# Non-local attention block with softmax, output convolution, batch norm and residual

A Trainium2 kernel in raw Bass, and a series of changes to it. Each change is traced through the code, then its result is given.

The kernel walks over all images in 128-row tiles; each engine runs its own block of steps, unrolled at both ends and held in a `Fori` loop between. For each tile the PE forms scores from high and low parts of theta and phi, the Vector engine takes the row maximum, the Scalar engine applies `Exp`, the Pool scales the rows, and the PE transposes them. The transposed probabilities are split into fp16 high and low parts, summed against g in `ps_y`, convolved into `ps_misc` (the last half goes partly through `ps_scores`) and added to the residual. The sync engine loads inputs, restacks the theta and phi parts and stores results. Two-deep and four-deep rings of SBUF and PSUM buffers carry the pipeline, and only counting semaphores order the engines.

## The inputs

The reference program's inputs, by name, type and shape:

~~~text
x: float32 [8, 128, 32, 32]
L0_conv_w_g: float32 [64, 128]
L0_conv_b_g: float32 [64]
L0_conv_w_theta: float32 [64, 128]
L0_conv_b_theta: float32 [64]
L0_conv_w_phi: float32 [64, 128]
L0_conv_b_phi: float32 [64]
L0_conv_w_out: float32 [128, 64]
L0_conv_b_out: float32 [128]
L0_conv_bn_gamma: float32 [128]
L0_conv_bn_beta: float32 [128]
L0_conv_bn_mean: float32 [128]
L0_conv_bn_var: float32 [128]
~~~

## The kernel

This version passes the check below.

~~~python
def build_nonlocal_attention(nc, x, w_tp_t, w_g_t, w_out_t, channel_vectors, out):
    from contextlib import ExitStack
    import concourse.bass as bass
    from concourse import mybir
    F32 = mybir.dt.float32
    F32R = mybir.dt.float32r
    F16 = mybir.dt.float16
    ALU = mybir.AluOpType
    ACT = mybir.ActivationFunctionType
    AX = mybir.AxisListType
    B, C, H, W = x.shape
    N = H * W
    CI = w_g_t.shape[1]
    P = 128
    BANK = 512
    EPS = 1e-5
    PROB_SCALE = 2.0 ** 15
    G_TOP = 2.0 ** 14
    G_LEAST = 1e-30
    MT = N // P
    TILES = B * MT
    HALF_TILES = BANK // P
    HALVES = TILES // HALF_TILES
    PER_IMAGE = N // BANK
    STEPS = 2 * MT
    LAG = 4
    FIRST_G_LATER = 3
    STACKS = 6
    PROB_RING = 4
    WARM_UP = 10
    LAST_PIECES = (slice(0, BANK - P), slice(BANK - P, BANK))
    FIRST_ORDER = ((0, 0), (1, 0), (1, 1), (0, 1))
    assert (C, CI, MT, PER_IMAGE, HALF_TILES) == (P, P // 2, 8, 2, 4) and B % 2 == 0
    x_v = x.rearrange("b c h w -> c b (h w)")
    out_v = out.rearrange("b c h w -> c b (h w)")
    with ExitStack() as ctx:
        def sbuf(name, shape, dt):
            return ctx.enter_context(nc.sbuf_tensor(name, shape, dt))
        def psum(name, shape, dt=F32):
            return ctx.enter_context(nc.psum_tensor(name, shape, dt))
        def sem(name):
            return ctx.enter_context(nc.semaphore(name))
        w_tp = sbuf("w_tp", [P, 4 * CI], F32)
        wg = sbuf("wg", [P, CI], F32)
        w_tp_hi = sbuf("w_tp_hi", [P, P], F32R)
        w_tp_lo = sbuf("w_tp_lo", [P, P], F32R)
        wout = sbuf("wout", [P, C + 1], F32)
        vec = sbuf("vec", [P, 8], F32)
        ident = sbuf("ident", [P, P], F32)
        warm = sbuf("warm", [P, P], F32)
        table_probe = sbuf("table_probe", [P, 1], F32)
        bn = sbuf("bn", [P, 8], F32)
        BIAS_TP, BIAS_TT, BIAS_PP, B_OUT, GAMMA, BETA, MEAN, VAR = (vec[:, i:i + 1] for i in range(8))
        VAR_EPS, STD, RSTD, INV, MEAN_INV, BETA_SHIFT, BIAS_SUM, SHIFT = (bn[:, i:i + 1] for i in range(8))
        x_in = [sbuf(f"x_in{i}", [P, N], F32) for i in range(2)]
        x_hi = sbuf("x_hi", [P, N], F32R)
        x_lo = sbuf("x_lo", [P, N], F32R)
        qk = sbuf("qk", [P, N], F32)
        hi = sbuf("hi", [P, N], F32R)
        lo = sbuf("lo", [P, N], F32R)
        theta_hl = [sbuf(f"theta_hl{i}", [P, N], F32R) for i in range(2)]
        phi_hh = [sbuf(f"phi_hh{i}", [P, N], F32R) for i in range(2)]
        phi_ll = [sbuf(f"phi_ll{i}", [P, N], F32R) for i in range(2)]
        g_channels = sbuf("g_channels", [P, BANK], F32)
        g_raw = sbuf("g_raw", [P, MT, CI], F32)
        g_scaled = sbuf("g_scaled", [P, MT, CI], F32)
        g_parts = [sbuf(f"g_parts{i}", [P, MT, 2 * CI], F16) for i in range(2)]
        g_peak = sbuf("g_peak", [P, 2], F32)
        g_peak_all = sbuf("g_peak_all", [P, 2], F32)
        g_unit = sbuf("g_unit", [P, 2], F32)
        g_factor = sbuf("g_factor", [P, 2], F32)
        y_unit = sbuf("y_unit", [P, 2], F32)
        resid = [sbuf(f"resid{i}", [P, N], F32) for i in range(2)]
        probs = [sbuf(f"probs{i}", [P, N], F32) for i in range(PROB_RING)]
        neg_max = sbuf("neg_max", [P, STEPS], F32)
        row_sum = sbuf("row_sum", [P, STEPS], F32)
        inv_sum = sbuf("inv_sum", [P, STEPS], F32)
        pt_hi = [sbuf(f"pt_hi{i}", [P, MT, BANK], F16) for i in range(2)]
        pt_lo = [sbuf(f"pt_lo{i}", [P, MT, BANK], F16) for i in range(2)]
        y_norm = sbuf("y_norm", [P, BANK], F32)
        ps_scores = [psum(f"ps_scores{i}", [P, N]) for i in range(2)]
        ps_flip = [psum(f"ps_flip{i}", [P, BANK]) for i in range(2)]
        ps_y = psum("ps_y", [P, BANK])
        ps_misc = psum("ps_misc", [P, BANK])
        w_tp_in = sem("w_tp_in")
        w_g_in = sem("w_g_in")
        w_out_in = sem("w_out_in")
        vectors_in = sem("vectors_in")
        x_arrived = [[sem(f"x_arrived{i}{c}") for c in range(PER_IMAGE)] for i in range(2)]
        stacked = [sem(f"stacked{i}") for i in range(2)]
        stored = [sem(f"stored{i}") for i in range(2)]
        ident_zero = sem("ident_zero")
        ident_ready = sem("ident_ready")
        warm_ready = sem("warm_ready")
        bn_step = sem("bn_step")
        bn_std = sem("bn_std")
        g_bias_ready = sem("g_bias_ready")
        shift_ready = sem("shift_ready")
        first_proj = sem("first_proj")
        first_hi = sem("first_hi")
        first_lo = sem("first_lo")
        w_hi_ready = sem("w_hi_ready")
        w_lo_ready = sem("w_lo_ready")
        x_hi_ready = sem("x_hi_ready")
        x_lo_ready = sem("x_lo_ready")
        proj_ready = sem("proj_ready")
        proj_out = sem("proj_out")
        hi_ready = sem("hi_ready")
        lo_ready = sem("lo_ready")
        g_ready = sem("g_ready")
        g_channels_out = sem("g_channels_out")
        g_flipped = sem("g_flipped")
        g_out = sem("g_out")
        g_peak_ready = sem("g_peak_ready")
        g_peak_everywhere = sem("g_peak_everywhere")
        g_unit_ready = sem("g_unit_ready")
        g_factor_ready = sem("g_factor_ready")
        g_hi_ready = sem("g_hi_ready")
        g_scaled_ready = sem("g_scaled_ready")
        g_split = sem("g_split")
        resid_ready = sem("resid_ready")
        scores_ready = sem("scores_ready")
        max_ready = sem("max_ready")
        probs_ready = sem("probs_ready")
        flipped = sem("flipped")
        pt_hi_ready = sem("pt_hi_ready")
        pt_lo_ready = sem("pt_lo_ready")
        y_ready = sem("y_ready")
        inv_sum_ready = sem("inv_sum_ready")
        probs_scaled = sem("probs_scaled")
        y_unit_ready = sem("y_unit_ready")
        y_scaled = sem("y_scaled")
        conv_ready = sem("conv_ready")
        result_ready = sem("result_ready")
        block = ctx.enter_context(nc.Block())
        def tile_at(it, k):
            return it * STEPS + k
        def half_at(it, k):
            return it * (STEPS // HALF_TILES) + k // HALF_TILES
        def image_at(it, k):
            return it * (STEPS // MT) + k // MT
        def exists(index, count):
            return not isinstance(index, int) or 0 <= index < count
        def wait(eng, semaphore, value):
            if not isinstance(value, int) or value > 0:
                eng.wait_ge(semaphore, value)
        def tile_is(it, k, t):
            return isinstance(it, int) and tile_at(it, k) == t
        def is_first(image):
            return isinstance(image, int) and image == 0
        def g_step(image, j):
            return j + FIRST_G_LATER if is_first(image) else j
        def run_steps(eng, step, head=MT):
            turns = (TILES - head - MT) // STEPS
            for k in range(head):
                step(0, k)
            with eng.Fori(0, turns) as it:
                for k in range(head, head + STEPS):
                    step(it, k)
            for k in range(head, TILES - turns * STEPS + LAG):
                step(turns, k)
        @block.sync
        def _(sp):
            def load_x(b, r):
                for c in range(PER_IMAGE):
                    cols = slice(c * BANK, (c + 1) * BANK)
                    src = x_v[:, b, cols] if isinstance(b, int) else x_v[:, bass.ds(b, 1), cols]
                    sp.dma_start(x_in[r][:, cols], src).then_inc(x_arrived[r][c], 16)
            load_x(0, 0)
            sp.dma_start(wg[:, :], w_g_t).then_inc(w_g_in, 16)
            sp.dma_start(wout[0:CI, :], w_out_t).then_inc(w_out_in, 16)
            sp.dma_start(wout[CI:P, :], w_out_t).then_inc(w_out_in, 16)
            load_x(1, 1)
            def store(it, k):
                h = half_at(it, k)
                if not exists(h, HALVES):
                    return
                part = (k // HALF_TILES) % PER_IMAGE
                ring = (k // MT) % 2
                sp.wait_ge(result_ready, h + 1)
                cols = slice(part * BANK, (part + 1) * BANK)
                dst = out_v[:, image_at(it, k), cols] if isinstance(h, int) else \
                    out_v[:, bass.ds(image_at(it, k), 1), cols]
                sp.dma_start(dst, resid[ring][:, cols]).then_inc(stored[ring], 16)
            def restack(target, to, source, start, r):
                sp.dma_start(target[to:to + CI, :].bitcast(F32),
                             source[start:start + CI, :].bitcast(F32)).then_inc(stacked[r], 16)
            def image(it, k):
                b, r = image_at(it, k), (k // MT) % 2
                store(it, k - 2 * MT + HALF_TILES)
                if exists(b + 2, B):
                    sp.wait_ge(g_ready, b + 1)
                    sp.wait_ge(resid_ready, b + 1)
                    load_x(b + 2, r)
                if exists(b + 1, B):
                    sp.wait_ge(hi_ready, b + 1)
                    restack(theta_hl[1 - r], 0, hi, 0, 1 - r)
                    restack(phi_hh[1 - r], 0, hi, CI, 1 - r)
                    restack(phi_hh[1 - r], CI, hi, CI, 1 - r)
                store(it, k - MT)
                if exists(b + 1, B):
                    sp.wait_ge(lo_ready, 2 * b + 2)
                    restack(theta_hl[1 - r], CI, lo, 0, 1 - r)
                    restack(phi_ll[1 - r], 0, lo, CI, 1 - r)
                    restack(phi_ll[1 - r], CI, lo, CI, 1 - r)
            image(0, 0)
            image(0, MT)
            with sp.Fori(1, B // 2 - 1) as it:
                image(it, 0)
                image(it, MT)
            image(B // 2 - 1, 0)
            image(B // 2 - 1, MT)
            store(B // 2, -2 * MT + HALF_TILES)
            store(B // 2, -MT)
            for n, piece in enumerate(LAST_PIECES):
                sp.wait_ge(result_ready, HALVES + n)
                cols = slice(N - BANK + piece.start, N - BANK + piece.stop)
                sp.dma_start(out_v[:, B - 1, cols], resid[1][:, cols]).then_inc(stored[1], 16)
            sp.wait_ge(stored[0], 16 * HALVES // 2)
            sp.wait_ge(stored[1], 16 * (HALVES // 2 + 1))
        @block.gpsimd
        def _(pool):
            nc.gpsimd.memset(ident[:, :], 0.0).then_inc(ident_zero, 1)
            pool.wait_ge(ident_zero, 1)
            nc.gpsimd.affine_select(out=ident[:, :], in_=ident[:, :], compare_op=ALU.not_equal, fill=1.0,
                                    base=0, pattern=[[-1, P]], channel_multiplier=1).then_inc(ident_ready, 1)
            level = pool.alloc_register("level")
            def hold(semaphore, value):
                if not isinstance(value, int):
                    pool.reg_mov(level, value)
                    pool.wait_ge(ident_ready, 1)
                    pool.wait_ge(semaphore, level)
                elif value > 0:
                    pool.wait_ge(semaphore, value)
            def step(it, k):
                b, j, r = image_at(it, k), k % MT, k // MT % 2
                t = tile_at(it, k - 1)
                if exists(t, TILES):
                    p = probs[(k - 1) % PROB_RING]
                    at = (k - 1) % STEPS
                    hold(inv_sum_ready, t + 1)
                    nc.gpsimd.tensor_scalar(out=p[:, :], in0=p[:, :], scalar1=inv_sum[:, at:at + 1],
                                            scalar2=1.0, op0=ALU.mult, op1=ALU.mult).then_inc(probs_scaled, 1)
                if tile_is(it, k, 1):
                    spread_peak(0, 0)
                if j == g_step(b, 0) and exists(b, B):
                    hold(g_factor_ready, b + 1)
                    nc.gpsimd.tensor_scalar(out=g_parts[r][:, :, 0:CI], in0=g_raw[:, :, :],
                                            scalar1=g_factor[:, r:r + 1], scalar2=1.0,
                                            op0=ALU.mult, op1=ALU.mult).then_inc(g_hi_ready, 1)
                    nc.gpsimd.tensor_scalar(out=g_scaled[:, :, :], in0=g_raw[:, :, :],
                                            scalar1=g_factor[:, r:r + 1], scalar2=1.0,
                                            op0=ALU.mult, op1=ALU.mult).then_inc(g_scaled_ready, 1)
                if j == g_step(b, 1) and exists(b, B):
                    hold(g_hi_ready, b + 1)
                    hold(g_scaled_ready, b + 1)
                    nc.gpsimd.tensor_tensor(g_parts[r][:, :, CI:2 * CI], g_scaled[:, :, :],
                                            g_parts[r][:, :, 0:CI], ALU.subtract).then_inc(g_split, 1)
                if j == 2 and exists(b + 1, B):
                    hold(proj_out, 2 * b + 2)
                    if exists(b - 1, B) or not isinstance(b, int):
                        hold(stacked[r], it * 16 * STACKS + 16 * STACKS * ((k // MT + 1) // 2))
                    nc.gpsimd.tensor_scalar(out=hi[:, :], in0=qk[:, :], scalar1=1.0, scalar2=0.0,
                                            op0=ALU.mult, op1=ALU.add).then_inc(hi_ready, 1)
                if j in (3, 4) and exists(b + 1, B):
                    cols = slice((j - 3) * BANK, (j - 2) * BANK)
                    hold(hi_ready, b + 1)
                    nc.gpsimd.tensor_tensor(lo[:, cols], qk[:, cols], hi[:, cols].bitcast(F32),
                                            ALU.subtract).then_inc(lo_ready, 1)
                if j == 5 and exists(b + 2, B):
                    hold(g_ready, b + 2)
                    split_x(it * 16 + 16 * (k // STEPS + 2), r, 0)
                if j in (6, 7) and exists(b + 2, B):
                    split_x(b + 2, r, j - 5)
                if j == 1 and exists(b, B):
                    hold(shift_ready, 1)
                    for c in range(PER_IMAGE):
                        hold(x_arrived[r][c], it * 16 + 16 * (k // STEPS + 1))
                    hold(stored[r], it * 16 * PER_IMAGE + 16 * PER_IMAGE * (k // STEPS))
                    nc.gpsimd.tensor_scalar(out=resid[r][:, :], in0=x_in[r][:, :], scalar1=SHIFT, scalar2=1.0,
                                            op0=ALU.add, op1=ALU.mult).then_inc(resid_ready, 1)
                if j == 7 and exists(b + 1, B):
                    spread_peak(b + 1, 1 - r)
            def split_x(count, r, part):
                if part == 0:
                    for c in range(PER_IMAGE):
                        hold(x_arrived[r][c], count)
                    nc.gpsimd.tensor_scalar(out=x_hi[:, :], in0=x_in[r][:, :], scalar1=1.0, scalar2=0.0,
                                            op0=ALU.mult, op1=ALU.add).then_inc(x_hi_ready, 1)
                else:
                    cols = slice((part - 1) * BANK, part * BANK)
                    hold(x_hi_ready, count)
                    nc.gpsimd.tensor_tensor(x_lo[:, cols], x_in[r][:, cols], x_hi[:, cols].bitcast(F32),
                                            ALU.subtract).then_inc(x_lo_ready, 1)
            def spread_peak(b, r):
                hold(g_peak_ready, b + 1)
                nc.gpsimd.partition_all_reduce(g_peak_all[:, r:r + 1], g_peak[:, r:r + 1], P,
                                               bass.bass_isa.ReduceOp.max).then_inc(g_peak_everywhere, 1)
            theta_phi = w_tp[:, CI:3 * CI]
            pool.wait_ge(w_tp_in, 16)
            nc.gpsimd.tensor_scalar(out=w_tp_hi[:, :], in0=theta_phi, scalar1=1.0, scalar2=0.0,
                                    op0=ALU.mult, op1=ALU.add).then_inc(w_hi_ready, 1)
            pool.wait_ge(w_hi_ready, 1)
            nc.gpsimd.tensor_tensor(w_tp_lo[:, :], theta_phi, w_tp_hi[:, :].bitcast(F32),
                                    ALU.subtract).then_inc(w_lo_ready, 1)
            split_x(16, 1, 0)
            split_x(1, 1, 1)
            split_x(1, 1, 2)
            run_steps(pool, step, head=STEPS)
        @block.scalar
        def _(act):
            def evacuate_g(b, source, target):
                wait(act, g_split, b)
                nc.scalar.activation(target, source, ACT.Copy).then_inc(g_out, 1)
            def scale_y(h, r, source, cols):
                act.wait_ge(y_ready, h + 1)
                nc.scalar.activation(y_norm[:, cols], source, ACT.Copy,
                                     scale=y_unit[:, r:r + 1]).then_inc(y_scaled, 1)
            act.dma_start(w_tp[:, :], w_tp_t).then_inc(w_tp_in, 16)
            act.dma_start(vec[:, :], channel_vectors).then_inc(vectors_in, 16)
            act.wait_ge(bn_step, 1)
            nc.scalar.activation(STD, VAR_EPS, ACT.Sqrt).then_inc(bn_std, 1)
            act.wait_ge(bn_std, 1)
            nc.scalar.activation(table_probe[:, :], STD, ACT.Exp)
            for n, (is_phi, c) in enumerate(FIRST_ORDER):
                cols = slice(c * BANK, (c + 1) * BANK)
                target, bias = ((theta_hl[0], BIAS_TT), (phi_hh[0], BIAS_PP))[is_phi]
                act.wait_ge(first_proj, n + 1)
                nc.scalar.activation(target[:, cols], ps_scores[1 - is_phi][:, cols], ACT.Identity,
                                     bias=bias).then_inc(first_hi, 1)
            act.wait_ge(g_ready, 1)
            evacuate_g(0, ps_flip[0][:, :], g_raw[:, :, :].rearrange("p t c -> p (t c)"))
            def step(it, k):
                image, j = image_at(it, k), k % MT
                if j in (1, 2) and exists(image + 1, B):
                    c = j - 1
                    act.wait_ge(proj_ready, 2 * image + c + 1)
                    wait(act, lo_ready, 2 * image)
                    nc.scalar.activation(qk[:, c * BANK:(c + 1) * BANK], ps_misc[:, :], ACT.Identity,
                                         bias=BIAS_TP).then_inc(proj_out, 1)
                h = half_at(it, k - 10)
                if j % HALF_TILES == 2 and exists(h, HALVES - 2):
                    act.wait_ge(y_unit_ready, image_at(it, k - 10) + 1)
                    scale_y(h, (k - 10) // MT % 2, ps_y[:, :], slice(0, BANK))
                if tile_is(it, k, TILES + 1):
                    scale_y(HALVES - 2, 1, ps_y[:, :], slice(0, BANK))
                if j == 4 and exists(image + 1, B):
                    act.wait_ge(g_ready, image + 2)
                    nc.scalar.activation(g_channels[:, :], ps_misc[:, :], ACT.Copy).then_inc(g_channels_out, 1)
                if j == 5 and exists(image + 1, B):
                    act.wait_ge(g_flipped, image + 1)
                    evacuate_g(image + 1, ps_misc[:, :].rearrange("p (a c i) -> p a c i", c=PER_IMAGE, i=CI),
                               g_raw[:, :, :].rearrange("p (c a) i -> p a c i", c=PER_IMAGE))
                t = tile_at(it, k - 2)
                if exists(t, TILES):
                    slot, ring = (k - 2) % HALF_TILES, (k - 2) // HALF_TILES % 2
                    if slot == 0:
                        wait(act, y_ready, half_at(it, k - 2) - 1)
                    for c in range(2):
                        act.wait_ge(flipped, 2 * t + c + 1)
                        nc.scalar.activation(
                            pt_hi[ring][:, c * HALF_TILES:(c + 1) * HALF_TILES, slot * P:(slot + 1) * P],
                            ps_flip[c][:, :].rearrange("p (a n) -> p a n", n=P),
                            ACT.Copy, scale=PROB_SCALE).then_inc(pt_hi_ready, 1)
                t = tile_at(it, k)
                if exists(t, TILES):
                    act.wait_ge(max_ready, t + 1)
                    wait(act, flipped, 2 * (t - PROB_RING) + 2)
                    nc.scalar.activation(probs[k % PROB_RING][:, :], ps_scores[k % 2][:, :], ACT.Exp,
                                         bias=neg_max[:, k % STEPS:k % STEPS + 1],
                                         accum_out=row_sum[:, k % STEPS:k % STEPS + 1]).then_inc(probs_ready, 1)
            run_steps(act, step)
            act.wait_ge(conv_ready, HALVES - 1)
            scale_y(HALVES - 1, 1, ps_y[:, LAST_PIECES[0]], LAST_PIECES[0])
            scale_y(HALVES, 1, ps_scores[0][:, 0:P], LAST_PIECES[1])
        @block.vector
        def _(dve):
            nc.vector.memset(warm[:, :], 0.0).then_inc(warm_ready, 1)
            dve.wait_ge(vectors_in, 16)
            nc.vector.tensor_scalar(out=VAR_EPS, in0=VAR, scalar1=EPS, scalar2=None,
                                    op0=ALU.add).then_inc(bn_step, 1)
            dve.wait_ge(bn_std, 1)
            nc.vector.reciprocal(RSTD, STD).then_inc(bn_step, 1)
            dve.wait_ge(bn_step, 2)
            nc.vector.tensor_tensor(INV, GAMMA, RSTD, ALU.mult).then_inc(bn_step, 1)
            dve.wait_ge(bn_step, 3)
            nc.vector.tensor_tensor(MEAN_INV, MEAN, INV, ALU.mult).then_inc(bn_step, 1)
            dve.wait_ge(bn_step, 4)
            nc.vector.tensor_tensor(BETA_SHIFT, BETA, MEAN_INV, ALU.subtract).then_inc(bn_step, 1)
            for n, (is_phi, c) in enumerate(FIRST_ORDER):
                cols = slice(c * BANK, (c + 1) * BANK)
                high, target, bias, rows = ((theta_hl[0], theta_hl[0], BIAS_TT, slice(CI, P)),
                                            (phi_hh[0], phi_ll[0], BIAS_PP, slice(0, P)))[is_phi]
                dve.wait_ge(first_hi, n + 1)
                nc.vector.scalar_tensor_tensor(out=target[rows, cols], in0=ps_scores[1 - is_phi][rows, cols],
                                               scalar=bias[rows, :], in1=high[rows, cols].bitcast(F32),
                                               op0=ALU.add, op1=ALU.subtract).then_inc(first_lo, 1)
            def peak_of_g(b, r):
                dve.wait_ge(g_out, b + 1)
                wait(dve, g_peak_everywhere, b - 1)
                nc.vector.tensor_reduce(out=g_peak[:, r:r + 1], in_=g_raw[:, :, :], op=ALU.max, axis=AX.XY,
                                        apply_absolute_value=True).then_inc(g_peak_ready, 1)
            def row_maximum(t, k):
                dve.wait_ge(scores_ready, t + 1)
                nc.vector.tensor_reduce(out=neg_max[:, k % STEPS:k % STEPS + 1], in_=ps_scores[k % 2][:, :],
                                        op=ALU.max, axis=AX.X, negate=True).then_inc(max_ready, 1)
            def add_residual(h, target, source):
                dve.wait_ge(conv_ready, h + 1)
                nc.vector.scalar_tensor_tensor(out=target, in0=source, scalar=INV, in1=target,
                                               op0=ALU.mult, op1=ALU.add).then_inc(result_ready, 1)
            row_maximum(0, 0)
            dve.wait_ge(g_bias_ready, 1)
            nc.vector.tensor_tensor(BIAS_SUM, ps_flip[1][:, 0:1], B_OUT, ALU.add).then_inc(bn_step, 1)
            dve.wait_ge(bn_step, 6)
            nc.vector.scalar_tensor_tensor(out=SHIFT, in0=BIAS_SUM, scalar=INV, in1=BETA_SHIFT,
                                           op0=ALU.mult, op1=ALU.add).then_inc(shift_ready, 1)
            def step(it, k):
                image, j = image_at(it, k), k % MT
                t = tile_at(it, k - 1)
                if exists(t, TILES):
                    at = (k - 1) % STEPS
                    dve.wait_ge(probs_ready, t + 1)
                    nc.vector.reciprocal(inv_sum[:, at:at + 1], row_sum[:, at:at + 1]).then_inc(inv_sum_ready, 1)
                h = half_at(it, k - 11)
                if j % HALF_TILES == 3 and exists(h, HALVES - 2):
                    ring, part = (k - 11) // MT % 2, (k - 11) // HALF_TILES % PER_IMAGE
                    dve.wait_ge(resid_ready, image_at(it, k - 11) + 1)
                    add_residual(h, resid[ring][:, part * BANK:(part + 1) * BANK], ps_misc[:, :])
                if tile_is(it, k, 1):
                    peak_of_g(0, 0)
                if j == 6 and exists(image + 1, B):
                    peak_of_g(image + 1, (k // MT + 1) % 2)
                if j == (2 if is_first(image) else 0) and exists(image, B):
                    r = k // MT % 2
                    dve.wait_ge(g_peak_everywhere, image + 1)
                    nc.vector.tensor_scalar(out=g_unit[:, r:r + 1], in0=g_peak_all[:, r:r + 1],
                                            scalar1=G_LEAST, scalar2=1.0 / G_TOP,
                                            op0=ALU.max, op1=ALU.mult).then_inc(g_unit_ready, 1)
                    dve.wait_ge(g_unit_ready, image + 1)
                    nc.vector.reciprocal(g_factor[:, r:r + 1], g_unit[:, r:r + 1]).then_inc(g_factor_ready, 1)
                    nc.vector.tensor_scalar(out=y_unit[:, r:r + 1], in0=g_unit[:, r:r + 1],
                                            scalar1=1.0 / PROB_SCALE, scalar2=None,
                                            op0=ALU.mult).then_inc(y_unit_ready, 1)
                t = tile_at(it, k - 2)
                if exists(t, TILES):
                    slot, ring = (k - 2) % HALF_TILES, (k - 2) // HALF_TILES % 2
                    for c in range(2):
                        where = (slice(None), slice(c * HALF_TILES, (c + 1) * HALF_TILES),
                                 slice(slot * P, (slot + 1) * P))
                        dve.wait_ge(pt_hi_ready, 2 * t + c + 1)
                        nc.vector.scalar_tensor_tensor(
                            out=pt_lo[ring][where], in0=ps_flip[c][:, :].rearrange("p (a n) -> p a n", n=P),
                            scalar=PROB_SCALE, in1=pt_hi[ring][where],
                            op0=ALU.mult, op1=ALU.subtract).then_inc(pt_lo_ready, 1)
                t = tile_at(it, k + 1)
                if exists(t, TILES):
                    row_maximum(t, k + 1)
            run_steps(dve, step)
            dve.wait_ge(resid_ready, B)
            add_residual(HALVES - 2, resid[1][:, 0:BANK], ps_misc[:, :])
            add_residual(HALVES - 1, resid[1][:, BANK:N - P], ps_scores[1][:, 0:BANK - P])
            add_residual(HALVES, resid[1][:, N - P:N], ps_scores[0][:, BANK:BANK + P])
        @block.tensor
        def _(pe):
            def project(weights, c, r, arrived, target, done):
                pe.wait_ge(x_arrived[r][c], arrived)
                nc.tensor.matmul(target, weights, x_in[r][:, c * BANK:(c + 1) * BANK],
                                 start=True, stop=True).then_inc(done, 1)
            def first_g(tiles):
                for m in tiles:
                    last = nc.tensor.matmul(ps_flip[0][:, m * CI:(m + 1) * CI], x_in[0][:, m * P:(m + 1) * P],
                                            wg[:, :], start=True, stop=True)
                return last
            def scores(t, it, k):
                r, cols = k // MT % 2, slice(k % MT * P, (k % MT + 1) * P)
                if k % MT == 0 and not (isinstance(t, int) and t == 0):
                    pe.wait_ge(stacked[r], it * 16 * STACKS + 16 * STACKS * ((k // MT + 1) // 2))
                if isinstance(t, int) and t < 2:
                    pe.wait_ge(first_lo, (len(FIRST_ORDER) - 1, len(FIRST_ORDER))[t])
                wait(pe, probs_ready, t - 1)
                for n, phi in enumerate((phi_hh[r], phi_ll[r])):
                    for c in range(PER_IMAGE):
                        cc = slice(c * BANK, (c + 1) * BANK)
                        last = nc.tensor.matmul(ps_scores[k % 2][:, cc], theta_hl[r][:, cols], phi[:, cc],
                                                start=(n == 0), stop=(n == 1))
                last.then_inc(scores_ready, 1)
            def weighted_sum(quarters, ring, r, target, to, cols):
                g = g_parts[r]
                for quarter in quarters:
                    for m in (2 * quarter, 2 * quarter + 1):
                        nc.tensor.matmul(target[:, to], g[:, m, :], pt_hi[ring][:, m, cols],
                                         start=(m == 0), stop=False, skip_group_check=True)
                    for side in range(2):
                        m = 2 * quarter + side
                        last = nc.tensor.matmul(target[side * CI:(side + 1) * CI, to], g[:, m, 0:CI],
                                                pt_lo[ring][:, m, cols], start=False, stop=(m >= MT - 2),
                                                skip_group_check=True)
                if quarters[-1] == HALF_TILES - 1:
                    last.then_inc(y_ready, 1)
            def convolve(h, target, cols):
                pe.wait_ge(y_scaled, h + 1)
                nc.tensor.matmul(target, wout[:, 0:C], y_norm[:, cols],
                                 start=True, stop=True).then_inc(conv_ready, 1)
            pe.wait_ge(warm_ready, 1)
            for _ in range(WARM_UP):
                nc.tensor.matmul(ps_y[:, 0:P], warm[:, :], warm[:, :], start=True, stop=True)
            pe.wait_ge(w_tp_in, 16)
            for is_phi, c in FIRST_ORDER:
                project(w_tp[:, 2 * CI * is_phi:2 * CI * (is_phi + 1)], c, 0, 16,
                        ps_scores[1 - is_phi][:, c * BANK:(c + 1) * BANK], first_proj)
            pe.wait_ge(w_g_in, 16)
            first_g(range(MT // 2))
            scores(0, 0, 0)
            first_g(range(MT // 2, MT)).then_inc(g_ready, 1)
            pe.wait_ge(w_out_in, 32)
            nc.tensor.matmul(ps_flip[1][:, 0:1], wout[0:CI, 0:C], wout[0:CI, C:C + 1],
                             start=True, stop=True).then_inc(g_bias_ready, 1)
            pe.wait_ge(ident_ready, 1)
            def step(it, k):
                image, j = image_at(it, k), k % MT
                t = tile_at(it, k - 2)
                if exists(t, TILES):
                    pe.wait_ge(probs_scaled, t + 1)
                    for c in range(2):
                        if isinstance(t, int) and t == 0:
                            pe.wait_ge(*((g_out, 1), (shift_ready, 1))[c])
                        wait(pe, pt_lo_ready, 2 * t + c - 1)
                        for a in range(HALF_TILES):
                            m = c * HALF_TILES + a
                            last = nc.tensor.transpose(ps_flip[c][:, a * P:(a + 1) * P],
                                                       probs[(k - 2) % PROB_RING][:, m * P:(m + 1) * P],
                                                       ident[:, :])
                        last.then_inc(flipped, 1)
                t = tile_at(it, k + 1)
                if exists(t, TILES):
                    scores(t, it, k + 1)
                image, j = image_at(it, k), k % MT
                more = exists(image + 1, B)
                if j in (0, 1) and more:
                    if j == 0:
                        if isinstance(image, int) and image == 0:
                            pe.wait_ge(w_lo_ready, 1)
                        pe.wait_ge(x_lo_ready, 2 * image + 2)
                    else:
                        pe.wait_ge(proj_out, 2 * image + 1)
                    cols = slice(j * BANK, (j + 1) * BANK)
                    for n, (w, xs) in enumerate(((w_tp_hi, x_hi), (w_tp_lo, x_hi), (w_tp_hi, x_lo))):
                        last = nc.tensor.matmul(ps_misc[:, :], w[:, :], xs[:, cols],
                                                start=(n == 0), stop=(n == 2))
                    last.then_inc(proj_ready, 1)
                h = half_at(it, k - 10)
                if j % HALF_TILES == 2 and exists(h, HALVES - 2):
                    if more:
                        pe.wait_ge(*((proj_out, 2 * image + 2) if j == 2 else (g_out, image + 2)))
                    else:
                        wait(pe, result_ready, h)
                    convolve(h, ps_misc[:, :], slice(0, BANK))
                if j == 3 and more:
                    wait(pe, proj_out, 2 * image + 2)
                    wait(pe, result_ready, 2 * image - 1)
                    for c in range(PER_IMAGE):
                        last = nc.tensor.matmul(ps_misc[c * CI:(c + 1) * CI, :], wg[:, :],
                                                x_in[(k // MT + 1) % 2][:, c * BANK:(c + 1) * BANK],
                                                start=True, stop=True, skip_group_check=True)
                    last.then_inc(g_ready, 1)
                if j == 4 and more:
                    pe.wait_ge(g_channels_out, image + 1)
                    for a in range(HALF_TILES):
                        last = nc.tensor.transpose(ps_misc[:, a * P:(a + 1) * P],
                                                   g_channels[:, a * P:(a + 1) * P], ident[:, :])
                    last.then_inc(g_flipped, 1)
                h, quarter = half_at(it, k - 6), (k - 6) % HALF_TILES
                if exists(h, HALVES - 2):
                    if quarter == 0:
                        pe.wait_ge(pt_lo_ready, 2 * HALF_TILES * h + 2 * HALF_TILES)
                        pe.wait_ge(g_split, image_at(it, k - 6) + 1)
                        wait(pe, y_scaled, h)
                    weighted_sum((quarter,), (k - 6) // HALF_TILES % 2, (k - 6) // MT % 2,
                                 ps_y, slice(0, BANK), slice(0, BANK))
                if tile_is(it, k, TILES - 2):
                    pe.wait_ge(pt_lo_ready, 2 * (TILES - HALF_TILES))
                    pe.wait_ge(g_split, B)
                    pe.wait_ge(y_scaled, HALVES - 2)
                for tile, quarters in ((TILES - 2, (0,)), (TILES - 1, (1, 2)), (TILES, (3,))):
                    if tile_is(it, k, tile):
                        weighted_sum(quarters, 0, 1, ps_y, slice(0, BANK), slice(0, BANK))
            run_steps(pe, step)
            whole = tuple(range(HALF_TILES))
            pe.wait_ge(result_ready, HALVES - 2)
            convolve(HALVES - 2, ps_misc[:, :], slice(0, BANK))
            pe.wait_ge(pt_lo_ready, 2 * TILES - 2)
            weighted_sum(whole, 1, 1, ps_y, LAST_PIECES[0], LAST_PIECES[0])
            pe.wait_ge(pt_lo_ready, 2 * TILES)
            pe.wait_ge(probs_ready, TILES)
            weighted_sum(whole, 1, 1, ps_scores[0], slice(0, P), LAST_PIECES[1])
            convolve(HALVES - 1, ps_scores[1][:, 0:BANK - P], LAST_PIECES[0])
            convolve(HALVES, ps_scores[0][:, BANK:BANK + P], LAST_PIECES[1])
def kernel(x, L0_conv_w_g, L0_conv_b_g, L0_conv_w_theta, L0_conv_b_theta, L0_conv_w_phi, L0_conv_b_phi,
           L0_conv_w_out, L0_conv_b_out, L0_conv_bn_gamma, L0_conv_bn_beta, L0_conv_bn_mean, L0_conv_bn_var):
    import concourse.bacc as bacc
    import numpy as np
    from concourse import mybir
    from concourse.bass_utils import run_bass_kernel_spmd
    def rows(*parts):
        return np.ascontiguousarray(np.stack([np.asarray(p) for p in parts], axis=1))
    theta, phi = np.asarray(L0_conv_w_theta), np.asarray(L0_conv_w_phi)
    w_tp_t = np.ascontiguousarray(np.concatenate([theta, theta, phi, phi]).T)
    w_g_t = np.ascontiguousarray(np.asarray(L0_conv_w_g).T)
    w_out_t = np.ascontiguousarray(np.concatenate([np.asarray(L0_conv_w_out).T,
                                                   np.asarray(L0_conv_b_g)[:, None]], axis=1))
    b_theta, b_phi = np.asarray(L0_conv_b_theta), np.asarray(L0_conv_b_phi)
    vectors = rows(np.concatenate([b_theta, b_phi]), np.concatenate([b_theta, b_theta]),
                   np.concatenate([b_phi, b_phi]), L0_conv_b_out, L0_conv_bn_gamma,
                   L0_conv_bn_beta, L0_conv_bn_mean, L0_conv_bn_var)
    arrays = {"x_in_dram": np.ascontiguousarray(x), "w_tp_t_dram": w_tp_t, "w_g_t_dram": w_g_t,
              "w_out_t_dram": w_out_t, "vectors_dram": vectors}
    nc = bacc.Bacc("TRN2", target_bir_lowering=False, num_devices=1)
    args = [nc.dram_tensor(name, a.shape, mybir.dt.from_np(a.dtype), kind="ExternalInput").ap()
            for name, a in arrays.items()]
    shape = arrays["x_in_dram"].shape
    out = nc.dram_tensor("out_dram", shape, mybir.dt.float32, kind="ExternalOutput").ap()
    build_nonlocal_attention(nc, *args, out)
    return run_bass_kernel_spmd(nc, [arrays], core_ids=[0]).results[0]["out_dram"]
~~~

## The check

Each version is built for the chip and then run in the instruction-level simulator with its race detector on. The run must end, and the outputs must be finite and agree with the reference within bounds. A version can fail by a data race (a PSUM bank conflict among them), a semaphore race, a deadlock, NaN or inf, wrong values, a read of memory that it has not written, or a refusal by the build. The simulator fills memory that was never written with NaN and refuses most reads of bytes that still belong to an earlier tile.

## Change 1, to the kernel above

~~~diff
--- before.py
+++ after.py
@@ -148,8 +148,6 @@
             return isinstance(it, int) and tile_at(it, k) == t
         def is_first(image):
             return isinstance(image, int) and image == 0
-        def g_step(image, j):
-            return j + FIRST_G_LATER if is_first(image) else j
         def run_steps(eng, step, head=MT):
             turns = (TILES - head - MT) // STEPS
             for k in range(head):
@@ -243,7 +241,7 @@
                                             scalar2=1.0, op0=ALU.mult, op1=ALU.mult).then_inc(probs_scaled, 1)
                 if tile_is(it, k, 1):
                     spread_peak(0, 0)
-                if j == g_step(b, 0) and exists(b, B):
+                if j == 0 and exists(b, B) and not is_first(b):
                     hold(g_factor_ready, b + 1)
                     nc.gpsimd.tensor_scalar(out=g_parts[r][:, :, 0:CI], in0=g_raw[:, :, :],
                                             scalar1=g_factor[:, r:r + 1], scalar2=1.0,
@@ -251,9 +249,9 @@
                     nc.gpsimd.tensor_scalar(out=g_scaled[:, :, :], in0=g_raw[:, :, :],
                                             scalar1=g_factor[:, r:r + 1], scalar2=1.0,
                                             op0=ALU.mult, op1=ALU.mult).then_inc(g_scaled_ready, 1)
-                if j == g_step(b, 1) and exists(b, B):
+                if j == 1 and exists(b, B) and not is_first(b):
                     hold(g_hi_ready, b + 1)
-                    hold(g_scaled_ready, b + 1)
+                    hold(g_scaled_ready, b)
                     nc.gpsimd.tensor_tensor(g_parts[r][:, :, CI:2 * CI], g_scaled[:, :, :],
                                             g_parts[r][:, :, 0:CI], ALU.subtract).then_inc(g_split, 1)
                 if j == 2 and exists(b + 1, B):
@@ -441,6 +439,16 @@
                     nc.vector.tensor_scalar(out=y_unit[:, r:r + 1], in0=g_unit[:, r:r + 1],
                                             scalar1=1.0 / PROB_SCALE, scalar2=None,
                                             op0=ALU.mult).then_inc(y_unit_ready, 1)
+                if tile_is(it, k, 2):
+                    dve.wait_ge(g_factor_ready, 1)
+                    nc.vector.tensor_scalar(out=g_parts[0][:, :, 0:CI], in0=g_raw[:, :, :],
+                                            scalar1=g_factor[:, 0:1], scalar2=None,
+                                            op0=ALU.mult).then_inc(g_hi_ready, 1)
+                if tile_is(it, k, 3):
+                    dve.wait_ge(g_hi_ready, 1)
+                    nc.vector.scalar_tensor_tensor(out=g_parts[0][:, :, CI:2 * CI], in0=g_raw[:, :, :],
+                                                   scalar=g_factor[:, 0:1], in1=g_parts[0][:, :, 0:CI],
+                                                   op0=ALU.mult, op1=ALU.subtract).then_inc(g_split, 1)
                 t = tile_at(it, k - 2)
                 if exists(t, TILES):
                     slot, ring = (k - 2) % HALF_TILES, (k - 2) // HALF_TILES % 2
~~~

For the first image, the two steps that fill `g_parts[0]` move from the Pool engine to the Vector engine, and the Pool's wait on `g_scaled_ready` drops by one. Two things are to be checked: whether every wait on `g_hi_ready`, `g_scaled_ready` and `g_split` counts the increments it needs from both engines, and whether `g_raw` stays unchanged until the Vector engine's second read of it ends.

`g_hi_ready` takes its first increment from the Vector `tensor_scalar` in step 2, and `g_split` its first from the `scalar_tensor_tensor` in step 3. The Pool skips image 0 through `not is_first(b)`, so up to image b it adds b to `g_hi_ready` and b to `g_scaled_ready`. With the Vector's 1, these meet `hold(g_hi_ready, b + 1)` and `hold(g_scaled_ready, b)` exactly. The Pool's pass for image 1 holds for `g_factor_ready` 2, raised at k = 8, behind steps 2 and 3 in the Vector's FIFO queue, so the Vector's increments come first. `g_split` ends at 1 + (B - 1), which `pe.wait_ge(g_split, B)` needs.

The next writer of `g_raw` is `evacuate_g(image + 1, ...)` at `j == 5` of image 0. There b is 1, and `wait(act, g_split, b)` waits for the increment that the second read itself raises. That read waits only for `g_hi_ready` 1 from its own engine, and step 2 waits for `g_factor_ready` 1, raised a few lines earlier. No circle arises, and both places hold.

Verdict: it passes the check.

Result: the version passed the check.

## Change 2, on top of change 1

~~~diff
--- before.py
+++ after.py
@@ -24,12 +24,11 @@
     PER_IMAGE = N // BANK
     STEPS = 2 * MT
     LAG = 4
-    FIRST_G_LATER = 3
     STACKS = 6
     PROB_RING = 4
-    WARM_UP = 10
+    WARM_UP = 5
     LAST_PIECES = (slice(0, BANK - P), slice(BANK - P, BANK))
-    FIRST_ORDER = ((0, 0), (1, 0), (1, 1), (0, 1))
+    NEEDED_BY_TILE_0 = 3
     assert (C, CI, MT, PER_IMAGE, HALF_TILES) == (P, P // 2, 8, 2, 4) and B % 2 == 0
     x_v = x.rearrange("b c h w -> c b (h w)")
     out_v = out.rearrange("b c h w -> c b (h w)")
@@ -82,6 +81,10 @@
         ps_flip = [psum(f"ps_flip{i}", [P, BANK]) for i in range(2)]
         ps_y = psum("ps_y", [P, BANK])
         ps_misc = psum("ps_misc", [P, BANK])
+        first_order = ((0, slice(0, P), ps_misc[:, 0:P]), (1, slice(0, BANK), ps_scores[0][:, 0:BANK]),
+                       (1, slice(BANK, N), ps_scores[0][:, BANK:N]),
+                       (0, slice(P, BANK), ps_scores[1][:, P:BANK]),
+                       (0, slice(BANK, N), ps_scores[1][:, BANK:N]))
         w_tp_in = sem("w_tp_in")
         w_g_in = sem("w_g_in")
         w_out_in = sem("w_out_in")
@@ -320,11 +323,10 @@
             nc.scalar.activation(STD, VAR_EPS, ACT.Sqrt).then_inc(bn_std, 1)
             act.wait_ge(bn_std, 1)
             nc.scalar.activation(table_probe[:, :], STD, ACT.Exp)
-            for n, (is_phi, c) in enumerate(FIRST_ORDER):
-                cols = slice(c * BANK, (c + 1) * BANK)
+            for n, (is_phi, cols, projected) in enumerate(first_order):
                 target, bias = ((theta_hl[0], BIAS_TT), (phi_hh[0], BIAS_PP))[is_phi]
                 act.wait_ge(first_proj, n + 1)
-                nc.scalar.activation(target[:, cols], ps_scores[1 - is_phi][:, cols], ACT.Identity,
+                nc.scalar.activation(target[:, cols], projected, ACT.Identity,
                                      bias=bias).then_inc(first_hi, 1)
             act.wait_ge(g_ready, 1)
             evacuate_g(0, ps_flip[0][:, :], g_raw[:, :, :].rearrange("p t c -> p (t c)"))
@@ -385,12 +387,11 @@
             nc.vector.tensor_tensor(MEAN_INV, MEAN, INV, ALU.mult).then_inc(bn_step, 1)
             dve.wait_ge(bn_step, 4)
             nc.vector.tensor_tensor(BETA_SHIFT, BETA, MEAN_INV, ALU.subtract).then_inc(bn_step, 1)
-            for n, (is_phi, c) in enumerate(FIRST_ORDER):
-                cols = slice(c * BANK, (c + 1) * BANK)
+            for n, (is_phi, cols, projected) in enumerate(first_order):
                 high, target, bias, rows = ((theta_hl[0], theta_hl[0], BIAS_TT, slice(CI, P)),
                                             (phi_hh[0], phi_ll[0], BIAS_PP, slice(0, P)))[is_phi]
                 dve.wait_ge(first_hi, n + 1)
-                nc.vector.scalar_tensor_tensor(out=target[rows, cols], in0=ps_scores[1 - is_phi][rows, cols],
+                nc.vector.scalar_tensor_tensor(out=target[rows, cols], in0=projected[rows, :],
                                                scalar=bias[rows, :], in1=high[rows, cols].bitcast(F32),
                                                op0=ALU.add, op1=ALU.subtract).then_inc(first_lo, 1)
             def peak_of_g(b, r):
@@ -470,10 +471,6 @@
             add_residual(HALVES, resid[1][:, N - P:N], ps_scores[0][:, BANK:BANK + P])
         @block.tensor
         def _(pe):
-            def project(weights, c, r, arrived, target, done):
-                pe.wait_ge(x_arrived[r][c], arrived)
-                nc.tensor.matmul(target, weights, x_in[r][:, c * BANK:(c + 1) * BANK],
-                                 start=True, stop=True).then_inc(done, 1)
             def first_g(tiles):
                 for m in tiles:
                     last = nc.tensor.matmul(ps_flip[0][:, m * CI:(m + 1) * CI], x_in[0][:, m * P:(m + 1) * P],
@@ -484,7 +481,7 @@
                 if k % MT == 0 and not (isinstance(t, int) and t == 0):
                     pe.wait_ge(stacked[r], it * 16 * STACKS + 16 * STACKS * ((k // MT + 1) // 2))
                 if isinstance(t, int) and t < 2:
-                    pe.wait_ge(first_lo, (len(FIRST_ORDER) - 1, len(FIRST_ORDER))[t])
+                    pe.wait_ge(first_lo, (NEEDED_BY_TILE_0, len(first_order))[t])
                 wait(pe, probs_ready, t - 1)
                 for n, phi in enumerate((phi_hh[r], phi_ll[r])):
                     for c in range(PER_IMAGE):
@@ -513,9 +510,10 @@
             for _ in range(WARM_UP):
                 nc.tensor.matmul(ps_y[:, 0:P], warm[:, :], warm[:, :], start=True, stop=True)
             pe.wait_ge(w_tp_in, 16)
-            for is_phi, c in FIRST_ORDER:
-                project(w_tp[:, 2 * CI * is_phi:2 * CI * (is_phi + 1)], c, 0, 16,
-                        ps_scores[1 - is_phi][:, c * BANK:(c + 1) * BANK], first_proj)
+            for is_phi, cols, projected in first_order:
+                pe.wait_ge(x_arrived[0][cols.start // BANK], 16)
+                nc.tensor.matmul(projected, w_tp[:, 2 * CI * is_phi:2 * CI * (is_phi + 1)],
+                                 x_in[0][:, cols], start=True, stop=True).then_inc(first_proj, 1)
             pe.wait_ge(w_g_in, 16)
             first_g(range(MT // 2))
             scores(0, 0, 0)
~~~

The first projections are cut into five pieces, with theta's first 128 columns going to `ps_misc` and the rest of theta and phi staying in their `ps_scores` buffers, and `WARM_UP` falls to 5. Two things are to be checked: whether `NEEDED_BY_TILE_0` covers every operand of tile 0 and every read of `ps_scores[0]` before `scores` overwrites it, and whether `ps_misc` is fully read before its next write.

Tile 0 reads columns `0:P` of `theta_hl[0]` and all of `phi_hh[0]` and `phi_ll[0]`: pieces 0, 1 and 2 of `first_order`. The Vector engine handles pieces in order and waits for `first_hi` n + 1 before each, so `first_lo` 3 implies both engines are done with these three. Pieces 1 and 2 are the only ones in `ps_scores[0]`, so its readers are finished too. Tile 1 waits for 5, which adds the theta columns from `P` on and the last reads of `ps_scores[1]`.

`ps_misc[:, 0:P]` holds piece 0. Its next write is the image 1 projection at `j == 0` of step 0. The PE issues it after `scores(0, 0, 0)` and `scores(1, 0, 1)`, which waited for `first_lo` 3 and 5, so both reads of piece 0 have ended.

The five pieces lie in five different 512-column banks, so the PE may write a later piece while an earlier one is read. The warm-up touches only `ps_y`, which the first `weighted_sum` restarts with `start=(m == 0)`.

Verdict: it passes the check.

Result: the version passed the check.

## Change 3, to the kernel above

~~~diff
--- before.py
+++ after.py
@@ -27,7 +27,7 @@
     FIRST_G_LATER = 3
     STACKS = 6
     PROB_RING = 4
-    WARM_UP = 10
+    WARM_UP = 3
     LAST_PIECES = (slice(0, BANK - P), slice(BANK - P, BANK))
     FIRST_ORDER = ((0, 0), (1, 0), (1, 1), (0, 1))
     assert (C, CI, MT, PER_IMAGE, HALF_TILES) == (P, P // 2, 8, 2, 4) and B % 2 == 0
@@ -421,11 +421,6 @@
                     at = (k - 1) % STEPS
                     dve.wait_ge(probs_ready, t + 1)
                     nc.vector.reciprocal(inv_sum[:, at:at + 1], row_sum[:, at:at + 1]).then_inc(inv_sum_ready, 1)
-                h = half_at(it, k - 11)
-                if j % HALF_TILES == 3 and exists(h, HALVES - 2):
-                    ring, part = (k - 11) // MT % 2, (k - 11) // HALF_TILES % PER_IMAGE
-                    dve.wait_ge(resid_ready, image_at(it, k - 11) + 1)
-                    add_residual(h, resid[ring][:, part * BANK:(part + 1) * BANK], ps_misc[:, :])
                 if tile_is(it, k, 1):
                     peak_of_g(0, 0)
                 if j == 6 and exists(image + 1, B):
@@ -452,6 +447,11 @@
                             out=pt_lo[ring][where], in0=ps_flip[c][:, :].rearrange("p (a n) -> p a n", n=P),
                             scalar=PROB_SCALE, in1=pt_hi[ring][where],
                             op0=ALU.mult, op1=ALU.subtract).then_inc(pt_lo_ready, 1)
+                h = half_at(it, k - 11)
+                if j % HALF_TILES == 3 and exists(h, HALVES - 2):
+                    ring, part = (k - 11) // MT % 2, (k - 11) // HALF_TILES % PER_IMAGE
+                    dve.wait_ge(resid_ready, image_at(it, k - 11) + 1)
+                    add_residual(h, resid[ring][:, part * BANK:(part + 1) * BANK], ps_misc[:, :])
                 t = tile_at(it, k + 1)
                 if exists(t, TILES):
                     row_maximum(t, k + 1)
~~~

The Vector engine's `add_residual` call moves behind the `pt_lo` writes of the same step, and `WARM_UP` falls from 10 to 3. Two things are to be checked: whether `add_residual` can still raise `result_ready` for the PE without a cycle of waits through `pt_hi_ready`, and whether the projection into `ps_misc` at `j == 0` is ordered after the preceding `add_residual` has read that buffer.

At k = 11 the PE waits for `result_ready` 1 in its `j == 3` branch, and the Vector engine raises it in step 11, now behind the `pt_lo` writes of tile 9. Those need `pt_hi_ready` 20, hence `flipped` 20, which the PE's transposes raise at the head of step 11, ahead of that wait. `conv_ready` 1 comes from PE step 10. No circle closes.

At k = 15 the Vector engine adds half 1 and reads `ps_misc`. At k = 16, `j == 0`, the PE writes `ps_misc` with the next projection. Before that it waits for `probs_scaled` 15, reaching back to the reciprocal that opens Vector step 15; `pt_lo_ready` 28, the second `pt_lo` write of tile 13 in step 15; `probs_ready` 16, resting on a maximum from step 14; and `x_lo_ready` 6, from the Pool behind `inv_sum_ready` 15. `add_residual` now stands after all of these in the Vector queue, and this branch has no `result_ready` wait.

The write and the read share one bank on all partitions, unordered. By the Trainium skill, "PSUM — Partial Sum Buffer", the hardware does not arbitrate that.

Verdict: it fails with a data race.

Result: the version failed with a data race.

~~~text
PsumBankConflict: PSUM bank conflict (core 0): PE WRITE(ps_misc) and the earlier DVE READ(ps_misc) both use PSUM bank 7, partitions 0-31, and nothing orders them: the earlier instruction is DVE instruction #82 and engine PE is only synchronized with DVE instructions through #81. Two engines may not access one 2048-byte PSUM bank within the same 32-partition quadrant at the same time, reads included and whether or not their bytes overlap (here partitions 0-127 on DVE and 0-127 on PE): the bank is one single-ported RAM per partition and the hardware does not arbitrate. On trn2 the NEFF runs to completion and NRT reports TRAINIUM_NC_ERROR_TYPE_PSUM_COLLISION (NRT_EXEC_COMPLETED_WITH_ERR, code 1004), a colliding read can return corrupted data and a colliding Activation or DVE write is mostly dropped; measured for every pairing of a PE write, an Activation read or write and a DVE read or write in one block, clean across quadrants and across banks. Order the two with a semaphore wait, or put them on different banks. (neuron-cc's scheduler fences such pairs, in a pass concourse does not run; Tile serializes the accesses to each PSUM bank.)
[cut]
~~~

## Change 4, on top of change 2

~~~diff
--- before.py
+++ after.py
@@ -26,7 +26,7 @@
     LAG = 4
     STACKS = 6
     PROB_RING = 4
-    WARM_UP = 5
+    WARM_UP = 6
     LAST_PIECES = (slice(0, BANK - P), slice(BANK - P, BANK))
     NEEDED_BY_TILE_0 = 3
     assert (C, CI, MT, PER_IMAGE, HALF_TILES) == (P, P // 2, 8, 2, 4) and B % 2 == 0
@@ -391,7 +391,7 @@
                 high, target, bias, rows = ((theta_hl[0], theta_hl[0], BIAS_TT, slice(CI, P)),
                                             (phi_hh[0], phi_ll[0], BIAS_PP, slice(0, P)))[is_phi]
                 dve.wait_ge(first_hi, n + 1)
-                nc.vector.scalar_tensor_tensor(out=target[rows, cols], in0=projected[rows, :],
+                nc.vector.scalar_tensor_tensor(out=target[rows, cols], in0=ps_scores[1 - is_phi][rows, cols],
                                                scalar=bias[rows, :], in1=high[rows, cols].bitcast(F32),
                                                op0=ALU.add, op1=ALU.subtract).then_inc(first_lo, 1)
             def peak_of_g(b, r):
~~~

In the first projections the Vector engine takes its PSUM input from `ps_scores[1 - is_phi][rows, cols]` instead of `projected[rows, :]`, and `WARM_UP` rises to 6. Two things are to be checked: whether for each entry of `first_order` that slice holds the projection that the PE wrote, and whether each `first_lo` increment still marks the last read of the piece's PSUM source.

`first_order` sends phi's two pieces to `ps_scores[0]` and theta's columns `P:BANK` and `BANK:N` to the same columns of `ps_scores[1]`. For these four entries `ps_scores[1 - is_phi][rows, cols]` is the slice that the PE wrote. Entry 0 is theta with `slice(0, P)`, and its projection goes to `ps_misc[:, 0:P]`. The Vector engine now reads rows 64 to 127, columns 0 to 127 of `ps_scores[1]` for it. No projection writes those columns. Their first writer is `scores(1, 0, 1)`, which waits for `first_lo` 5, and the faulty read must itself deliver the first of those five. The words are therefore unwritten whenever the read runs.

`first_lo` still follows the last read of `ps_misc`, because the Vector engine waits for `first_hi` 1 from the Scalar engine's read of it.

A second fault is that the PE writes `P:BANK` in the same bank without waiting for this read. That needs both accesses, whereas the read alone meets the unwritten words. On a chip the low part of theta would be formed from stale data.

Verdict: it reads memory that it has not written, or goes out of bounds.

Result: the version read memory that it had not written, or went out of bounds.

~~~text
RuntimeError: Attempt to read data for psum tensor ps_scores1 (id: 2) accessed memory that's uninitialized
~~~

## Change 5, on top of change 2

~~~diff
--- before.py
+++ after.py
@@ -26,7 +26,7 @@
     LAG = 4
     STACKS = 6
     PROB_RING = 4
-    WARM_UP = 5
+    WARM_UP = 6
     LAST_PIECES = (slice(0, BANK - P), slice(BANK - P, BANK))
     NEEDED_BY_TILE_0 = 3
     assert (C, CI, MT, PER_IMAGE, HALF_TILES) == (P, P // 2, 8, 2, 4) and B % 2 == 0
@@ -328,10 +328,11 @@
                 act.wait_ge(first_proj, n + 1)
                 nc.scalar.activation(target[:, cols], projected, ACT.Identity,
                                      bias=bias).then_inc(first_hi, 1)
-            act.wait_ge(g_ready, 1)
-            evacuate_g(0, ps_flip[0][:, :], g_raw[:, :, :].rearrange("p t c -> p (t c)"))
             def step(it, k):
                 image, j = image_at(it, k), k % MT
+                if tile_is(it, k, 1):
+                    act.wait_ge(g_ready, 1)
+                    evacuate_g(0, ps_flip[0][:, :], g_raw[:, :, :].rearrange("p t c -> p (t c)"))
                 if j in (1, 2) and exists(image + 1, B):
                     c = j - 1
                     act.wait_ge(proj_ready, 2 * image + c + 1)
@@ -515,8 +516,9 @@
                 nc.tensor.matmul(projected, w_tp[:, 2 * CI * is_phi:2 * CI * (is_phi + 1)],
                                  x_in[0][:, cols], start=True, stop=True).then_inc(first_proj, 1)
             pe.wait_ge(w_g_in, 16)
+            scores(0, 0, 0)
             first_g(range(MT // 2))
-            scores(0, 0, 0)
+            scores(1, 0, 1)
             first_g(range(MT // 2, MT)).then_inc(g_ready, 1)
             pe.wait_ge(w_out_in, 32)
             nc.tensor.matmul(ps_flip[1][:, 0:1], wout[0:CI, 0:C], wout[0:CI, C:C + 1],
@@ -538,7 +540,7 @@
                                                        ident[:, :])
                         last.then_inc(flipped, 1)
                 t = tile_at(it, k + 1)
-                if exists(t, TILES):
+                if exists(t, TILES) and not tile_is(it, k, 0):
                     scores(t, it, k + 1)
                 image, j = image_at(it, k), k % MT
                 more = exists(image + 1, B)
~~~

The PE issues `scores` for tiles 0 and 1 earlier among the `first_g` matmuls, the Scalar engine's first `evacuate_g` moves into step 1, and `WARM_UP` becomes 6. Two things are to be checked: whether the chain through `first_lo`, `g_ready`, `g_out` and `proj_out` closes without a cycle of waits, and whether `scores(1, 0, 1)` overwrites `ps_scores[1]` only after its last reader.

`scores(0, 0, 0)` waits for `first_lo` 3 and `scores(1, 0, 1)` for 5; their `probs_ready` values, -1 and 0, emit no wait. `first_lo` depends on the projections already issued, on `first_hi`, which the Scalar engine raises before its steps, and on the batch-norm setup in front of it, which waits on no step. So the PE reaches the last `first_g` and raises `g_ready` without needing any step. The Scalar engine's step 0 needs `max_ready` 1, from tile 0's scores; step 1 then finds `g_ready` 1 and raises `g_out`. It next needs `proj_ready` 1, from PE step 0, and its `proj_out` 1 releases PE step 1. `peak_of_g(0, 0)` waits for `g_out` in Vector step 1, after the maximum of tile 1 in step 0. In PE step 2 the transposes wait for `g_out` 1 before overwriting `ps_flip[0]`. No circle closes.

`ps_scores[1]` holds pieces 3 and 4 of `first_order`. Each Vector read follows the Scalar read through `first_hi`, so `first_lo` 5 ends all reads of it. `not tile_is(it, k, 0)` drops the call in step 0, so `scores_ready` still rises once per tile.

Verdict: it passes the check.

Result: the version passed the check.

## Change 6, on top of change 2

~~~diff
--- before.py
+++ after.py
@@ -28,6 +28,8 @@
     PROB_RING = 4
     WARM_UP = 5
     LAST_PIECES = (slice(0, BANK - P), slice(BANK - P, BANK))
+    FIRST_ORDER = ((0, slice(0, P)), (1, slice(0, BANK)), (1, slice(BANK, N)),
+                   (0, slice(P, BANK)), (0, slice(BANK, N)))
     NEEDED_BY_TILE_0 = 3
     assert (C, CI, MT, PER_IMAGE, HALF_TILES) == (P, P // 2, 8, 2, 4) and B % 2 == 0
     x_v = x.rearrange("b c h w -> c b (h w)")
@@ -81,10 +83,6 @@
         ps_flip = [psum(f"ps_flip{i}", [P, BANK]) for i in range(2)]
         ps_y = psum("ps_y", [P, BANK])
         ps_misc = psum("ps_misc", [P, BANK])
-        first_order = ((0, slice(0, P), ps_misc[:, 0:P]), (1, slice(0, BANK), ps_scores[0][:, 0:BANK]),
-                       (1, slice(BANK, N), ps_scores[0][:, BANK:N]),
-                       (0, slice(P, BANK), ps_scores[1][:, P:BANK]),
-                       (0, slice(BANK, N), ps_scores[1][:, BANK:N]))
         w_tp_in = sem("w_tp_in")
         w_g_in = sem("w_g_in")
         w_out_in = sem("w_out_in")
@@ -323,10 +321,10 @@
             nc.scalar.activation(STD, VAR_EPS, ACT.Sqrt).then_inc(bn_std, 1)
             act.wait_ge(bn_std, 1)
             nc.scalar.activation(table_probe[:, :], STD, ACT.Exp)
-            for n, (is_phi, cols, projected) in enumerate(first_order):
+            for n, (is_phi, cols) in enumerate(FIRST_ORDER):
                 target, bias = ((theta_hl[0], BIAS_TT), (phi_hh[0], BIAS_PP))[is_phi]
                 act.wait_ge(first_proj, n + 1)
-                nc.scalar.activation(target[:, cols], projected, ACT.Identity,
+                nc.scalar.activation(target[:, cols], ps_scores[1 - is_phi][:, cols], ACT.Identity,
                                      bias=bias).then_inc(first_hi, 1)
             act.wait_ge(g_ready, 1)
             evacuate_g(0, ps_flip[0][:, :], g_raw[:, :, :].rearrange("p t c -> p (t c)"))
@@ -387,11 +385,11 @@
             nc.vector.tensor_tensor(MEAN_INV, MEAN, INV, ALU.mult).then_inc(bn_step, 1)
             dve.wait_ge(bn_step, 4)
             nc.vector.tensor_tensor(BETA_SHIFT, BETA, MEAN_INV, ALU.subtract).then_inc(bn_step, 1)
-            for n, (is_phi, cols, projected) in enumerate(first_order):
+            for n, (is_phi, cols) in enumerate(FIRST_ORDER):
                 high, target, bias, rows = ((theta_hl[0], theta_hl[0], BIAS_TT, slice(CI, P)),
                                             (phi_hh[0], phi_ll[0], BIAS_PP, slice(0, P)))[is_phi]
                 dve.wait_ge(first_hi, n + 1)
-                nc.vector.scalar_tensor_tensor(out=target[rows, cols], in0=projected[rows, :],
+                nc.vector.scalar_tensor_tensor(out=target[rows, cols], in0=ps_scores[1 - is_phi][rows, cols],
                                                scalar=bias[rows, :], in1=high[rows, cols].bitcast(F32),
                                                op0=ALU.add, op1=ALU.subtract).then_inc(first_lo, 1)
             def peak_of_g(b, r):
@@ -481,7 +479,7 @@
                 if k % MT == 0 and not (isinstance(t, int) and t == 0):
                     pe.wait_ge(stacked[r], it * 16 * STACKS + 16 * STACKS * ((k // MT + 1) // 2))
                 if isinstance(t, int) and t < 2:
-                    pe.wait_ge(first_lo, (NEEDED_BY_TILE_0, len(first_order))[t])
+                    pe.wait_ge(first_lo, (NEEDED_BY_TILE_0, len(FIRST_ORDER))[t])
                 wait(pe, probs_ready, t - 1)
                 for n, phi in enumerate((phi_hh[r], phi_ll[r])):
                     for c in range(PER_IMAGE):
@@ -510,9 +508,9 @@
             for _ in range(WARM_UP):
                 nc.tensor.matmul(ps_y[:, 0:P], warm[:, :], warm[:, :], start=True, stop=True)
             pe.wait_ge(w_tp_in, 16)
-            for is_phi, cols, projected in first_order:
+            for is_phi, cols in FIRST_ORDER:
                 pe.wait_ge(x_arrived[0][cols.start // BANK], 16)
-                nc.tensor.matmul(projected, w_tp[:, 2 * CI * is_phi:2 * CI * (is_phi + 1)],
+                nc.tensor.matmul(ps_scores[1 - is_phi][:, cols], w_tp[:, 2 * CI * is_phi:2 * CI * (is_phi + 1)],
                                  x_in[0][:, cols], start=True, stop=True).then_inc(first_proj, 1)
             pe.wait_ge(w_g_in, 16)
             first_g(range(MT // 2))
~~~

Theta's first 128 columns are projected into `ps_scores[1]` instead of `ps_misc`, with all three engines indexing `ps_scores` through `FIRST_ORDER`. Two things are to be checked: whether columns `0:P` of `ps_scores[1]` keep their values through the later `start=True` matmul on `P:BANK`, and whether that matmul's write is kept apart from the Scalar and Vector reads of the same bank.

The matmul on `slice(P, BANK)` has `start=True` and writes columns 128 to 511 of `ps_scores[1]`. Columns 0 to 127, written by the first matmul, lie in the same 512-column bank. The Trainium skill, "PSUM — Partial Sum Buffer", says that the first matmul of a group clears the written-bits of the bank and leaves the data of columns it does not write. Nothing later accumulates on those projected values, so they survive.

The Scalar engine reads `ps_scores[1][:, 0:P]` once `first_proj` reaches 1, after the first matmul. The matmul on `P:BANK` is the fourth in the PE's loop. Its only own wait is `x_arrived[0][0]` at 16, already met by the first matmul, and the loop contains no wait on `first_hi` or `first_lo`. So neither access is ordered before the other: a PE write and a Scalar read meet in one bank on all 128 partitions.

The Vector read of the same piece has the same fault, but it waits for `first_hi` 1, so the Scalar read comes earlier. Disjoint columns do not help, because a bank serves one engine at a time within a 32-partition quadrant.

Verdict: it fails with a data race.

Result: the version failed with a data race.

~~~text
PsumBankConflict: PSUM bank conflict (core 0): Activation READ(ps_scores1) and the earlier PE WRITE(ps_scores1) both use PSUM bank 2, partitions 0-31, and nothing orders them: the earlier instruction is PE instruction #9 and engine Activation is only synchronized with PE instructions through #6. Two engines may not access one 2048-byte PSUM bank within the same 32-partition quadrant at the same time, reads included and whether or not their bytes overlap (here partitions 0-127 on PE and 0-127 on Activation): the bank is one single-ported RAM per partition and the hardware does not arbitrate. On trn2 the NEFF runs to completion and NRT reports TRAINIUM_NC_ERROR_TYPE_PSUM_COLLISION (NRT_EXEC_COMPLETED_WITH_ERR, code 1004), a colliding read can return corrupted data and a colliding Activation or DVE write is mostly dropped; measured for every pairing of a PE write, an Activation read or write and a DVE read or write in one block, clean across quadrants and across banks. Order the two with a semaphore wait, or put them on different banks. (neuron-cc's scheduler fences such pairs, in a pass concourse does not run; Tile serializes the accesses to each PSUM bank.)
[cut]
~~~
